# A change to a kernel

A Trainium2 kernel in raw Bass. Each change is traced through the code before it is run; then its result is given, and at the end why.

## The inputs

From the reference program:

~~~python
kernel_name = 'mk_xattn_ffn_d2_seqx_r8_fd5d6e'
~~~

The reference program's inputs, by name, type and shape:

~~~text
x: float32 [64, 64, 128]
ctx_1024: float32 [64, 64, 128]
mask_BxS2_fk1: float32 [64, 64]
mask_BxS2_if1: int32 [64, 64]
L0_xattn_Wq: float32 [128, 1024]
L0_xattn_Wkv: float32 [128, 2048]
L0_xattn_Wo: float32 [1024, 128]
L0_xattn_bo: float32 [128]
L0_ffn_gate_w: float32 [8, 128]
L0_ffn_W1: float32 [8, 192, 128]
L0_ffn_W2: float32 [8, 128, 96]
L0_ffn_Ws1: float32 [384, 128]
L0_ffn_Ws2: float32 [128, 192]
L1_xattn_Wq: float32 [128, 128]
L1_xattn_Wk: float32 [128, 128]
L1_xattn_Wv: float32 [128, 128]
L1_xattn_Wo: float32 [128, 128]
L1_xattn_bo: float32 [128]
L1_ffn_Wg: float32 [8, 128]
L1_ffn_W1: float32 [8, 341, 128]
L1_ffn_W2: float32 [8, 341, 128]
L1_ffn_W3: float32 [8, 128, 341]
~~~

## The kernel

This version passes the check below. Parts that the changes do not touch are left out, as marked.

~~~python
from contextlib import ExitStack
import numpy as np
import concourse.bass as bass
from concourse import mybir
F32 = mybir.dt.float32
F32R = mybir.dt.float32r
I32 = mybir.dt.int32
U32 = mybir.dt.uint32
ALU = mybir.AluOpType
ACT = mybir.ActivationFunctionType
AX_X = mybir.AxisListType.X
P = 128
B, S, D = 64, 64, 128
TOK = B * S
TILES = TOK // P
GROUPS = TILES // 2
GT = 2 * P
GB = GT // S
HEADS = 16
HP = HEADS // 2
# ... lines 21 to 23 left out
E = 8
# ... lines 25 to 33 left out
NT = 2 * TOK // P + E - 1
ROW = D + 2
# ... lines 36 to 39 left out
EPS = 1e-5
NEG = -1e30
MASK_TOL = 1e-8 + 1e-5
class Step:
    def __init__(self, first, reg=None, per=0):
        self.first, self.reg, self.per = first, reg, per
    def times(self, m, add=0):
        c = self.first * m + add
        return c if self.reg is None or not self.per * m else self.reg * (self.per * m) + c
    def plus(self, n):
        return Step(self.first + n, self.reg, self.per)
    def halved(self, add=0):
        c = (self.first + add) // 2
        return c if self.reg is None else self.reg * (self.per // 2) + c
    @property
    def parity(self):
        return self.first % 2
class Turn(Step):
# ... lines 58 to 60 left out
        self.bank = first % banks
    def earlier(self, add=0):
        c = self.first // self.banks + add
        return c if self.reg is None else self.reg * (self.per // self.banks) + c
class Slots:
    def __init__(self, base, sizes, has, first_body, last_body, banks):
        self.sizes, self.has, self.banks, self.before = sizes, has, banks, {}
        for g in range(first_body, last_body + 1):
            self.before[g] = base
            base += sum(n for k, n in sizes if has(g, k))
        self.end = base
        self.per_body = sum(n for _, n in sizes)
        assert 2 * self.per_body % banks == 0
    def turn(self, g, part, n=0):
        k = self.before[g.first] + n
        for name, size in self.sizes:
            if name == part:
                break
            if self.has(g.first, name):
                k += size
        return Turn(k, g.reg, self.per_body * g.per, self.banks)
def has_attn(g, part):
    return {"ln": 0 <= g + 2 < GROUPS, "X": 0 <= g + 1 < GROUPS, "QKa": 0 <= g + 1 < GROUPS,
            "QKb": 0 <= g + 1 < GROUPS, "Va": 0 <= g + 1 < GROUPS, "Vb": 0 <= g + 1 < GROUPS, "S": 0 <= g < GROUPS, "PTodd": 1 <= g <= GROUPS,
            "Wo": 1 <= g <= GROUPS, "tail": 1 <= g <= GROUPS, "PTeven": 0 <= g < GROUPS}[part]
def has_ffn(g, part):
# ... lines 87 to 120 stand in the diff
        v = load(tile, n) if load else None
        return lambda t: v[t.first - tile.first]
# ... lines 123 to 135 left out
def build(nc, x, ctxT, maskT, mask_rows, imask_rows, wa, woa, boa, wfa, wfo,
          wbg, wob, bob, wfb, wfbo, cosT, sinT, hm, vm, cz, rc, rows_d, y_d, out, upto=4):
    phases = range(min(upto, 3))
    with ExitStack() as ctx:
        def sb(name, shape, dt=F32):
            return ctx.enter_context(nc.sbuf_tensor(name, shape, dt))
        def ps(name, shape):
            return ctx.enter_context(nc.psum_tensor(name, shape, F32))
        def sem(name):
            return ctx.enter_context(nc.semaphore(name))
        xs = sb("xs", [P, TILES, D])
        ident = sb("ident", [P, P])
# ... lines 148 to 151 left out
        mhalf = sb("mhalf", [P, 2])
# ... lines 153 to 160 left out
        sml_h = sb("sml_h", [P, 5 * D + 2 * E], F32R)
        sml_l = sb("sml_l", [P, 5 * D + 2 * E], F32R)
# ... lines 163 to 166 left out
        xn = sb("xn", [P, 2, D])
# ... lines 168 to 171 left out
        xh = sb("xh", [P, 2, GT], F32R)
        xl = sb("xl", [P, 2, GT], F32R)
# ... lines 174 to 177 left out
        kT = sb("kT", [P, 2, HP, GT])
# ... lines 179 to 190 left out
        yT = sb("yT", [P, GT])
        lg = sb("lg", [P, 2, E])
        top = sb("top", [P, 2, E])
# ... lines 194 to 199 stand in the diff
        cum = sb("cum", [P, 2, 3, E])
        rankb = sb("rankb", [P, 2, E])
        prod = sb("prod", [P, 2, 2, E])
        slotf = sb("slotf", [P, 2, 2])
        slot = sb("slot", [P, 2, 4], I32)
# ... lines 205 to 219 left out
        oT1 = v[:, 1, 1, GT:2 * GT]
        hbuf = sm[:].rearrange("p a h q -> p (a h q)")[:, 0:4 * CH0].rearrange("p (n c) -> p n c", n=4)
        flat = pT[:].rearrange("p a h q -> p (a h q)")
# ... lines 223 to 232 stand in the diff
        yl = [t[:].rearrange("p a h t -> p (a h t)").rearrange("p (n c) -> p n c", n=TILES) for t in (qT, kT)]
        hT = qT[:, 0].rearrange("p h t -> p (h t)")[:, 0:1024].rearrange("p (n c) -> p n c", n=2)
        (rc_number, rc_first, rc_pad, rc_padnum, rc_edge, rc_upto, rc_tile, rc_unused, rc_before, rc_ones) = (
# ... lines 236 to 255 left out
        s.ln_stats = sem("ln_stats")
        s.var_ready = sem("var_ready")
        s.rstd_ready = sem("rstd_ready")
        s.xn_ready = sem("xn_ready")
# ... lines 260 to 289 left out
        s.dve_waited = sem("dve_waited")
        s.pool_waited = sem("pool_waited")
        s.gate_step = sem("gate_step")
        s.gate_exp_in = sem("gate_exp_in")
        s.gate_exp = sem("gate_exp")
# ... lines 295 to 304 stand in the diff
        s.scattered1 = sem("scattered1")
        s.counted = sem("counted")
# ... lines 307 to 324 left out
        def full(k):
            return ring_full[k.banks][k.bank]
        def free(k):
            return ring_free[k.banks][k.bank]
# ... lines 329 to 332 left out
        scattered = [s.scattered0, s.scattered1]
# ... lines 334 to 340 left out
        if upto < 4:
            wchunks = wchunks[:7]
# ... lines 343 to 353 stand in the diff
            return turn_of(ph, g, "Va", u) if u < 2 else turn_of(ph, g, "Vb", u - 2)
        block = ctx.enter_context(nc.Block())
        @block.sync
        def _(sp):
            def load_w(c):
                if c >= 2:
                    sp.wait_ge(s.w_split, c - 1)
                src, _, _, n = wchunks[c]
                sp.dma_start(wst[:, c % 2, 0:n], src).then_inc(w_landed[c % 2], 16)
            def loads(ph, g):
                if not has_attn(g.first, "ln"):
                    return
                p, a = g.parity, ph // 2 * GROUPS
                if g.first >= 0 or ph:
                    sp.wait_ge(s.cl_ready, g.times(1, a + 1))
                    sp.wait_ge(s.bias_ready, g.times(1, a + 1))
                sp.dma_start(cst[:, p, :], ctxT[:, bass.ds(g.times(GT, 2 * GT), GT)]).then_inc(ctx_in[p], 16)
                rows = mask_rows if ph == 0 else imask_rows
                dst = mrow[:, p, :] if ph == 0 else mrow[:, p, :].bitcast(I32)
                sp.dma_start(dst, rows[0:1, bass.ds(g.times(GT, 2 * GT), GT)].broadcast_to([P, GT])
                             ).then_inc(mrow_in[p], 16)
            xd = x.rearrange("(t p) d -> p t d", p=P)
            sp.dma_start(xs[:, 0:4, :], xd[:, 0:4, :]).then_inc(s.x_first, 16)
# ... lines 377 to 381 left out
            for dst, src in ((bo[0][:], boa), (bo[1][:], bob), (qmask[0:S, :], maskT), (qmask[S:P, :], maskT)):
                sp.dma_start(dst, src).then_inc(s.misc_in, 16)
            loads(0, Step(-1))
            sp.dma_start(xs[:, 4:TILES, :], xd[:, 4:TILES, :]).then_inc(s.x_rest, 16)
            load_w(4)
            load_w(5)
            for dst, src in ((ropec[:], cosT), (ropes[:], sinT), (headmask[:], hm), (causal[:], cz), (vmask[:], vm),
                             (wob_sb[:], wob), (w2a[:], wfo), (w2b[:], wfbo), (rcs[:], rc)):
# ... lines 390 to 404 stand in the diff
            sp.wait_ge(s.pads_stored, E * 16)
            def load_rows(j, base):
                if not has_expert(j.first, "U"):
                    return
                if j.first >= 4:
                    sp.wait_ge(s.e_numbered, j.times(1, -3))
                sp.dma_start(xt[:, j.first % 4, :], rows_d[bass.ds(base(j), P), :]).then_inc(row_in[j.first % 4], 16)
# ... lines 412 to 419 left out
            part = TILES // 4
# ... lines 421 to 431 left out
        def _(pool):
# ... lines 433 to 441 left out
            def rstd_of(ph, g):
                n = ph * GROUPS + 2
                pool.wait_ge(s.ln_stats, g.times(1, n + 1))
                pool.sem_inc(s.pool_waited, 1)
                nc.gpsimd.tensor_scalar(var[:, :], mv[:, :, 1], EPS, None, ALU.add).then_inc(s.var_ready, 1)
                pool.wait_ge(s.var_ready, g.times(1, n + 1))
                nc.gpsimd.tensor_tensor(rstd[:, :], var[:, :], mhalf[:, 0:2], ALU.pow).then_inc(s.rstd_ready, 1)
            def over_keys(t, p):
                return t[:, p, :].unsqueeze(2).broadcast_to([P, HEADS, S])
            def centre(tile, p):
                pool.wait_ge(s.maxed, tile + 1)
                t = sm[:, p].rearrange("p h (b k) -> p (h b) k", b=2)
                nc.gpsimd.tensor_tensor(t, t, over_keys(mx, p), ALU.subtract).then_inc(s.centred, 1)
            def normalise(tile, p):
                pool.wait_ge(s.sum_ready, tile + 1)
                t = sm[:, p].rearrange("p h (b k) -> p (h b) k", b=2)
                nc.gpsimd.tensor_tensor(t, t, over_keys(rinv, p), ALU.mult).then_inc(s.probs, 1)
            def attn_body(ph, g):
                f, n = g.first, ph // 2 * TILES
                if has_attn(f, "PTodd"):
# ... lines 462 to 467 stand in the diff
                    for u, dst in enumerate((qr, kT[:, (f + 1) % 2, 0, :])):
                        k = qk_turn(ph, g, u)
                        pool.wait_ge(free(k), k.earlier(1))
                        nc.gpsimd.tensor_tensor(dst, rope_t[:, 2 * u, :], rope_t[:, 2 * u + 1, :],
                                                ALU.add).then_inc(s.rope_done, 1)
                if has_attn(f, "S"):
# ... lines 474 to 489 stand in the diff
                            scatter(slot[:, b, 2 * t + k:2 * t + k + 1], rows[:, b, t, k, :], scattered[b])
            def expert_body(j, _):
                if has_expert(j.first, "Y"):
                    b = (j.first - 3) % 4
                    pool.wait_ge(s.e_copied, j.times(1, -2))
                    pool.sem_inc(s.pool_waited, 1)
                    nc.gpsimd.indirect_dma_start(y_d, bass.IndirectOffsetOnAxis(ap=idb[:, b:b + 1], axis=0),
# ... lines 497 to 506 stand in the diff
            run_tiles(pool, expert_body)
        @block.scalar
        def _(act):
            def take(k):
                act.wait_ge(full(k), k.earlier(1))
                return ST[:, k.bank, :]
            def copy(o, i):
                return nc.scalar.activation(o, i, ACT.Copy)
            def split_high(c):
                _, h, _, n = wchunks[c]
                act.wait_ge(w_landed[c % 2], 16 * (c // 2 + 1))
                copy(h, wst[:, c % 2, 0:n]).then_inc(s.w_high, 1)
            def x_high(ph, g):
                k = turn_of(ph, g, "X")
                copy(xh[:, (g.first + 1) % 2, :], take(k)[:, 0:GT]).then_inc(s.xh_ready, 1)
# ... lines 522 to 545 left out
            def attn_body(ph, g):
# ... lines 547 to 549 left out
                if has_attn(f, "X"):
                    b = (f + 1) % 2
                    x_high(ph, g)
                    act.wait_ge(ctx_in[b], g.plus(1).halved(a) * 16 + 16)
                    copy(ch[:, b, :], cst[:, b, :]).then_inc(s.ch_ready, 1)
# ... lines 555 to 558 left out
                if has_attn(f, "QKb") and ph == 0:
# ... lines 560 to 565 stand in the diff
                    values(g, 0)
                if has_attn(f, "Wo"):
                    k = turn_of(ph, g, "Wo")
                    nc.scalar.activation(yT[:, :], take(k)[:, 0:GT], ACT.Identity, bias=bo[ph // 2][:, 0:1]
                                         ).then_inc(free(k), 1)
                if has_attn(f, "Vb") and ph == 0:
                    values(g, 1)
# ... lines 573 to 578 stand in the diff
                f, lay = g.first, ph // 2
# ... lines 580 to 585 left out
                for j in range(nj):
# ... lines 587 to 592 left out
                    if has_ffn(f, "Tp" if j == 0 else "T0"):
# ... lines 594 to 596 left out
                            act.wait_ge(s.out_done, before)
# ... lines 598 to 611 stand in the diff
                    copy(xh[:, (f + 1) % 2, 0:P], take(EXPERT.turn(j, "X"))[:, 0:P]).then_inc(s.row_high, 1)
                if has_expert(f, "U"):
# ... lines 614 to 616 left out
                if has_expert(f, "H"):
# ... lines 618 to 620 left out
                    copy(hT[0:BL1, (f - 1) % 2, 0:BN1 * P], take(k)[0:BL1, 0:BN1 * P]).then_inc(free(k), 1)
            def gate_exp(lay, g):
                act.wait_ge(s.gate_exp_in, g.times(1, lay * GROUPS + 2))
                nc.scalar.activation(ex[:], ex[:], ACT.Exp).then_inc(s.gate_exp, 1)
            for c in range(2):
# ... lines 626 to 633 stand in the diff
            V = nc.vector
            def take(k):
                dve.wait_ge(full(k), k.earlier(1))
                return ST[:, k.bank, :]
            def split_low(c):
                _, h, l, n = wchunks[c]
                dve.wait_ge(s.w_high, c + 1)
                V.tensor_tensor(l, wst[:, c % 2, 0:n], h.bitcast(F32), ALU.subtract).then_inc(s.w_split, 1)
            def ln_stats(ph, g):
                f, n = g.first, ph * GROUPS + 2
                if f == -2:
                    if ph == 0:
                        dve.wait_ge(s.x_first, 16)
                    elif ph % 2:
                        last = turn_of(ph - 1, Step(GROUPS), "tail", 2 - (ph + 1) // 2)
                        dve.wait_ge(free(last), last.earlier(1))
                    else:
                        dve.wait_ge(s.x_added, TILES * (ph // 2) + 1)
                if f == 0 and ph == 0:
                    dve.wait_ge(s.x_rest, 16)
                for t in range(2):
                    V.bn_stats(stats[:, t, :], xs[:, bass.ds(g.times(2, 4 + t), 1), :].rearrange("p a d -> p (a d)")
                               ).then_inc(s.bn_done, 1)
                dve.wait_ge(s.bn_done, g.times(2, 2 * n + 2))
                dve.sem_inc(s.dve_waited, 1)
                V.bn_aggr(mv[:, 0, :], stats[:, 0, :])
                V.bn_aggr(mv[:, 1, :], stats[:, 1, :]).then_inc(s.ln_stats, 1)
            def ln_norm(ph, g):
# ... lines 662 to 672 stand in the diff
                k = turn_of(ph, g, "X")
                b = (g.first + 1) % 2
                dve.wait_ge(s.xh_ready, g.times(1, ph * GROUPS + 2))
                V.tensor_tensor(xl[:, b, :], take(k)[:, 0:GT], xh[:, b, :].bitcast(F32), ALU.subtract
                                ).then_inc(free(k), 1)
            def mask_and_max(ph, tile, g, p):
                b = g.parity
                dve.wait_ge(s.scores, tile + 1)
                dve.wait_ge(s.bias_ready, g.times(1, ph // 2 * GROUPS + 1))
                V.scalar_tensor_tensor(out=sm[:, p], in0=SC.rearrange("p a (h k) -> p (a h) k", h=4),
                                       scalar=float((DH0, DH1)[ph // 2]) ** -0.5,
                                       in1=bias[:, b, p * P:(p + 1) * P].unsqueeze(1).broadcast_to([P, HP, P]),
                                       op0=ALU.mult, op1=ALU.add).then_inc(s.masked, 1)
# ... lines 686 to 701 left out
            def masks(ph, g):
# ... lines 703 to 706 left out
                done = [0]
# ... lines 708 to 750 left out
            def attn_body(ph, g):
# ... lines 752 to 755 left out
                if has_attn(f, "X"):
                    x_low(ph, g)
                    dve.wait_ge(s.ch_ready, g.times(1, a + 2))
                    V.tensor_tensor(cl[:, b, :], cst[:, b, :], ch[:, b, :].bitcast(F32), ALU.subtract
# ... lines 760 to 765 stand in the diff
                    if ph == 0:
                        for u in range(4):
                            k = qk_turn(0, g, 2 * u + 1)
                            V.tensor_copy(kT[:, b, 2 * u:2 * u + 2, :], take(k).rearrange("p (h t) -> p h t", h=2)
                                          ).then_inc(free(k), 1)
                    else:
                        if f >= 0:
                            dve.wait_ge(s.rope_done, g.times(2, 2))
                        for u in range(2):
                            k = qk_turn(ph, g, u)
                            i = take(k)
                            for r, tab in enumerate((ropec, ropes)):
                                ins = V.tensor_tensor(
                                    rope_t[:, 2 * u + r, :].rearrange("p (b k) -> p b k", b=GB),
                                    i[:, r * GT:(r + 1) * GT].rearrange("p (b k) -> p b k", b=GB),
                                    tab[:, :].unsqueeze(1).broadcast_to([P, GB, S]), ALU.mult)
                            ins.then_inc(free(k), 1)
# ... lines 783 to 788 stand in the diff
                    sum_inverse(ph, g.times(2, n), g, 0)
                if has_attn(f, "Va"):
                    if ph == 0:
                        values(g, 0)
# ... lines 793 to 798 stand in the diff
                    values(g, 1)
                if has_attn(f, "tail"):
                    for u in range((2, 1)[ph // 2]):
                        k = turn_of(ph, g, "tail", u)
                        n_t = (1, 2)[ph // 2]
                        xg = xs[:, bass.ds(g.times(2, u - 2), n_t), :]
                        V.tensor_tensor(xg, take(k)[:, 0:n_t * D].rearrange("p (t d) -> p t d", t=n_t), xg, ALU.add
# ... lines 806 to 811 stand in the diff
                lay = ph // 2
                n0 = lay * GROUPS + 1
                k = turn_of(ph, g, "L")
                V.tensor_copy(lg[:], take(k)[:, 0:2 * E].rearrange("p (t e) -> p t e", t=2)
                              ).then_inc(free(k), 1)
                dve.wait_ge(free(k), k.earlier(1))
                dve.sem_inc(s.dve_waited, 1)
# ... lines 819 to 843 left out
            def gate_link(g, n0):
                done = [0]
                def step(ins):
                    done[0] += 1
                    ins.then_inc(s.gate_step, 1)
                    dve.wait_ge(s.gate_step, g.times(GATE_STEPS, n0 * GATE_STEPS + done[0]))
                return step
            def ffn_body(ph, g):
# ... lines 852 to 858 left out
                for j in range(nj):
# ... lines 860 to 878 left out
                    if (j == 1 and has_ffn(f, "Tp")) or (j == cn + 1 and has_ffn(f, "T0")):
# ... lines 880 to 882 left out
                        V.tensor_tensor(xt, AO[:, 1 if j == 1 else 0, 0:D], xt, ALU.add).then_inc(s.x_added, 1)
                    if f >= 0 and has_ffn(f, "X") and j == 1:
                        step = gate_top(ph, g)
                    if f >= 0 and has_ffn(f, "X") and j == 2:
                        gate_weights(ph, g, step)
                    if has_ffn(f, "ln") and j == 0:
# ... lines 889 to 914 stand in the diff
                    step(ins)
                    V.tensor_tensor(ex2[:], top[:, :, 0:2], top[:, :, 0:1].broadcast_to([P, 2, 2]), ALU.subtract
                                    ).then_inc(s.route_exp_in, 1)
# ... lines 918 to 921 left out
                    step(V.tensor_tensor(hot[:], iota8[:, :].unsqueeze(1).unsqueeze(1).broadcast_to([P, 2, 2, E]),
                                         topf[:, :, 0:2].unsqueeze(3).broadcast_to([P, 2, 2, E]), ALU.is_equal))
# ... lines 924 to 946 stand in the diff
                def step(ins):
                    done[0] += 1
                    ins.then_inc(s.table_step, 1)
                    dve.wait_ge(s.table_step, done[0])
# ... lines 951 to 978 left out
            def expert_body(j, _):
# ... lines 980 to 995 left out
                if has_expert(f, "U"):
# ... lines 997 to 1002 left out
                    V.scalar_tensor_tensor(out=hbuf[:, f % 4, 0:CH1], in0=GY[:, f % 2, 512:512 + CH1],
                                           scalar=xt[:, f % 4, D:D + 1], in1=ub[:, f % 2, 0:CH1],
                                           op0=ALU.mult, op1=ALU.mult).then_inc(s.e_hidden, 1)
            def add_places():
                part = TILES // 4
                for c in range(4):
                    dve.wait_ge(y_in[c], 32)
                    for k in range(2):
                        xc = xs[:, c * part:(c + 1) * part, :]
                        V.tensor_tensor(xc, xc, yl[k][:, c * part:(c + 1) * part, :], ALU.add).then_inc(s.added, 1)
                        dve.wait_ge(s.added, 2 * c + k + 1)
            dve.sem_inc(s.x_added, 1)
# ... lines 1015 to 1017 left out
            dve.wait_ge(s.misc_in, MISC)
# ... lines 1019 to 1030 stand in the diff
        @block.tensor
        def _(pe):
            T = nc.tensor
            def bank(k):
                if k.reg is not None or k.first >= k.banks:
                    pe.wait_ge(free(k), k.earlier())
                return ST[:, k.bank, :]
            def taken(k):
                pe.wait_ge(free(k), k.earlier(1))
            def waited():
                pe.sem_inc(s.pe_waited, 1)
            def split_product(o, wh, wl, mh, ml):
                T.matmul(o, wh, ml, start=True, stop=False)
                T.matmul(o, wh, mh, start=False, stop=False)
                return T.matmul(o, wl, mh, start=False, stop=True)
            def turn_x(ph, g):
                k = turn_of(ph, g, "X")
# ... lines 1048 to 1055 stand in the diff
                for u in turns:
                    k = qk_turn(ph, g, u)
# ... lines 1058 to 1060 left out
                    if u == 1:
                        pe.wait_ge(s.cl_ready, g.times(1, ph // 2 * GROUPS + 2))
# ... lines 1063 to 1149 left out
            def project_out(ph, g):
# ... lines 1151 to 1162 left out
                ins.then_inc(full(k), 1)
            def turn_back(ph, g):
                taken(turn_of(ph, g, "Wo"))
                for t in range(2):
                    if ph == 0 or t == 0:
                        k = turn_of(ph, g, "tail", t)
                        o = bank(k)
                    a = 0 if ph == 0 else t * P
# ... lines 1171 to 1176 stand in the diff
                    turn_x(ph, g)
                if has_attn(f, "S"):
# ... lines 1179 to 1186 left out
                    project_v(ph, g, (0, 1))
                if has_attn(f, "PTodd"):
# ... lines 1189 to 1194 stand in the diff
                    project_out(ph, g)
                if has_attn(f, "Vb") and ph == 0:
                    project_v(ph, g, (1,))
                if has_attn(f, "PTeven"):
# ... lines 1199 to 1204 stand in the diff
                k = turn_of(ph, g, "L")
                o = bank(k)
                taken(turn_of(ph, g, "X"))
                b, a = (g.first + 1) % 2, 5 * D + ph // 2 * E
                for t in range(2):
                    ins = split_product(o[:, t * E:(t + 1) * E], xh[:, b, t * P:(t + 1) * P], xl[:, b, t * P:(t + 1) * P],
                                        sml_h[:, a:a + E], sml_l[:, a:a + E])
                ins.then_inc(full(k), 1)
            def ffn_body(ph, g):
# ... lines 1214 to 1255 left out
            pe.wait_ge(s.w_split, 4)
            for ph in phases:
# ... lines 1258 to 1278 stand in the diff
                    k = EXPERT.turn(j, "X")
                    o = bank(k)
                    b = (f + 1) % 4
                    pe.wait_ge(row_in[b], Turn(f + 1, j.reg, j.per, 4).earlier(1) * 16)
                    T.transpose(o[:, 0:P], xt[:, b, 0:D], ident[:, :]).then_inc(full(k), 1)
# ... lines 1284 to 1293 left out
                if has_expert(f, "H"):
# ... lines 1295 to 1299 left out
                    ins.then_inc(full(k), 1)
# ... lines 1301 to 1310 left out
            def experts(tile, n):
                _, r = nc.values_load_multi_w_load_instructions(
                    tab_e[0:1, bass.ds(tile.times(1), n)], engines=[mybir.EngineType.PE], min_val=0,
# ... lines 1314 to 1320 stand in the diff
NAMES = ("x ctx_1024 mask_BxS2_fk1 mask_BxS2_if1 L0_xattn_Wq L0_xattn_Wkv L0_xattn_Wo L0_xattn_bo L0_ffn_gate_w "
         "L0_ffn_W1 L0_ffn_W2 L0_ffn_Ws1 L0_ffn_Ws2 L1_xattn_Wq L1_xattn_Wk L1_xattn_Wv L1_xattn_Wo L1_xattn_bo "
# ... lines 1323 to 1366 left out
def kernel(**inputs):
# ... lines 1368 to 1375 left out
    rows_d = nc.dram_tensor("rows_d", (E * REG, ROW), F32, kind="Internal").ap()
    y_d = nc.dram_tensor("y_d", (YROWS, D), F32, kind="Internal").ap()
# ... lines 1378 to 1380 left out
~~~

## The check

Each version is built for the chip and then run in the instruction-level simulator with its race detector on. The run must end, and the outputs must be finite and agree with the reference within bounds. A version can fail by a data race, a semaphore race, a deadlock, NaN or inf, wrong values, a read of memory that it has not written, or a refusal by the build. The simulator fills memory that was never written with NaN and refuses most reads of bytes that still belong to an earlier tile.

## Change 1, to the kernel above

~~~diff
--- before.py
+++ after.py
@@ -87,34 +87,38 @@
     return {"ln": 0 <= g + 2 < GROUPS, "X": 0 <= g + 1 < GROUPS, "Tp": 1 <= g <= GROUPS,
             "T0": 0 <= g < GROUPS, "L": 0 <= g + 1 < GROUPS, "T": 0 <= g < GROUPS}[part]
 def has_route(g, part):
-    return 0 <= g + 2 < GROUPS if part == "ln" else 0 <= g + 1 < GROUPS
+    gates, ranks = 0 <= g - 2 < GROUPS, 0 <= g - 3 < GROUPS
+    return {"gates": gates, "ranks": ranks, "Xr": gates, "LR": gates or ranks}[part]
+def has_attn_route(g, part):
+    return has_route(g, part) if part in ("Xr", "LR") else has_attn(g, part)
 def has_expert(j, part):
     return {"X": 0 <= j + 1 < NT, "U": 0 <= j < NT, "H": 0 <= j - 1 < NT, "O": 0 <= j - 2 < NT,
             "Y": 0 <= j - 3 < NT}[part]
 RING = (4, 2)
+LAST_BODY = (GROUPS, GROUPS, GROUPS + 2)
+LOOP_FIRST, LOOP_PAIRS = (1, 1, 5), (6, 6, 4)
 SLOTS = []
 for _ph in range(3):
     _lay = _ph // 2
     if _ph % 2 == 0:
         _sizes = [("X", 1), ("QKa", (6, 2)[_lay]), ("PTodd", 2), ("QKb", (2, 0)[_lay]), ("Va", (2, 1)[_lay]),
-                  ("Wo", 1), ("Vb", (2, 0)[_lay]), ("PTeven", 2), ("tail", (2, 1)[_lay])]
+                  ("Xr", _lay), ("Wo", 1), ("Vb", (2, 0)[_lay]), ("PTeven", 2), ("tail", (2, 1)[_lay]), ("LR", _lay)]
     else:
         _sizes = [("X", 1), ("Tp", 1), ("T0", 1), ("L", 1), ("T", 2 * CHN0 - 2)]
-    SLOTS.append(Slots(SLOTS[_ph - 2].end if _lay else 0, _sizes, (has_attn, has_ffn)[_ph % 2], -2, GROUPS,
-                       RING[_ph % 2]))
-ROUTE = Slots(SLOTS[1].end, [("X", 1), ("L", 1), ("R", 1)], has_route, -2, GROUPS, RING[1])
-EXPERT = Slots(ROUTE.end, [("X", 1), ("H", 1)], has_expert, -1, NT + 2, RING[1])
-LOOP_FIRST, LOOP_PAIRS = 1, 6
+    SLOTS.append(Slots(SLOTS[_ph - 2].end if _lay else 0, _sizes, (has_attn_route, has_ffn)[_ph % 2], -2,
+                       LAST_BODY[_ph], RING[_ph % 2]))
+EXPERT = Slots(SLOTS[1].end, [("X", 1), ("H", 1)], has_expert, -1, NT + 2, RING[1])
 TILE_FIRST, TILE_UNROLL = 5, 8
 TILE_TURNS = (NT - 1 - TILE_FIRST) // TILE_UNROLL
 TILE_END = TILE_FIRST + TILE_TURNS * TILE_UNROLL
-def run_bodies(eng, first, body):
-    for g in range(first, LOOP_FIRST):
+def run_bodies(eng, first, body, ph):
+    start, pairs = LOOP_FIRST[ph], LOOP_PAIRS[ph]
+    for g in range(first, start):
         body(Step(g))
-    with eng.Fori(0, LOOP_PAIRS) as i:
+    with eng.Fori(0, pairs) as i:
         for p in range(2):
-            body(Step(LOOP_FIRST + p, i, 2))
-    for g in range(LOOP_FIRST + 2 * LOOP_PAIRS, GROUPS + 1):
+            body(Step(start + p, i, 2))
+    for g in range(start + 2 * pairs, LAST_BODY[ph] + 1):
         body(Step(g))
 def run_tiles(eng, body, load=None):
     def values(tile, n):
@@ -194,6 +198,10 @@
         topi = sb("topi", [P, 2, E], U32)
         topf = sb("topf", [P, 2, E])
         rcs = sb("rcs", [P, RC_END])
+        stats_r = sb("stats_r", [P, 2, 6])
+        mv_r = sb("mv_r", [P, 2, 2])
+        var_r = sb("var_r", [P, 2])
+        rstd_r = sb("rstd_r", [P, 2])
         ex2 = sb("ex2", [P, 2, 2])
         hot = sb("hot", [P, 2, 2, E])
         both = sb("both", [P, 2, E])
@@ -223,10 +231,10 @@
         th = flat[:, 0:2 * CH0].rearrange("p (n c) -> p n c", n=2)
         ub = kT[:, 0].rearrange("p h t -> p (h t)")[:, 0:2 * CH0].rearrange("p (n c) -> p n c", n=2)
         vf = v[:].rearrange("p a b c -> p (a b c)")
-        rows = vf[:, 0:8 * ROW].rearrange("p (b t k c) -> p b t k c", b=2, t=2, k=2)
+        rows = kT[:, 0].rearrange("p h t -> p (h t)")[:, GT:GT + 8 * ROW].rearrange("p (b t k c) -> p b t k c", b=2, t=2, k=2)
         xt = vf[:, 8 * ROW:12 * ROW].rearrange("p (n c) -> p n c", n=4)
         yb = vf[:, 12 * ROW:12 * ROW + 4 * D].rearrange("p (n c) -> p n c", n=4)
-        padr = vf[:, 12 * ROW + 4 * D:20 * ROW + 4 * D].rearrange("p (e c) -> p e c", e=E)
+        padr = kT[:, 1].rearrange("p h t -> p (h t)")[:, GT:GT + 8 * ROW].rearrange("p (e c) -> p e c", e=E)
         cmp = flat[:, 2 * CH0:2 * CH0 + NTAB * (E + 7)]
         tj, te, tb, used, alt, tab_e, tab_b = (cmp[:, NTAB * (E + i):NTAB * (E + i + 1)] for i in range(7))
         tab_e, tab_b = tab_e.bitcast(I32), tab_b.bitcast(I32)
@@ -295,10 +303,17 @@
         s.w_ready = sem("w_ready")
         s.stored = sem("stored")
         s.pads_zero = sem("pads_zero")
+        s.r_bn_done = sem("r_bn_done")
+        s.r_stats = sem("r_stats")
+        s.r_var = sem("r_var")
+        s.r_rstd = sem("r_rstd")
+        s.r_xn_ready = sem("r_xn_ready")
+        s.r_xh_ready = sem("r_xh_ready")
         s.choices = sem("choices")
         s.route_exp_in = sem("route_exp_in")
         s.route_exp = sem("route_exp")
         s.route_step = sem("route_step")
+        s.place_step = sem("place_step")
         s.rows_ready = sem("rows_ready")
         s.rows_copied = sem("rows_copied")
         s.scattered0 = sem("scattered0")
@@ -343,11 +358,11 @@
         def chunks_at(ph, g):
             if ph == 0 and g in (-2, 0):
                 return [2, 3] if g else [4, 5, 6]
-            if ph == 2 and g in (14, 15, 16) and upto == 4:
-                return [7 + 2 * (g - 14), 8 + 2 * (g - 14)]
+            if ph == 2 and g in (-2, -1, 0):
+                return [11 + 2 * g, 12 + 2 * g]
             return []
         def turn_of(ph, g, part, n=0):
-            return (SLOTS + [ROUTE])[ph].turn(g, part, n)
+            return SLOTS[ph].turn(g, part, n)
         def qk_turn(ph, g, u):
             return turn_of(ph, g, "QKa", u) if u < 6 else turn_of(ph, g, "QKb", u - 6)
         def v_turn(ph, g, u):
@@ -390,15 +405,17 @@
                 sp.dma_start(dst, src).then_inc(s.later_in, 16)
             loads(0, Step(0))
             load_w(6)
-            run_bodies(sp, 1, lambda g: loads(0, g))
+            run_bodies(sp, 1, lambda g: loads(0, g), 0)
             if upto > 2:
                 if upto == 4:
                     load_w(7)
                     load_w(8)
-                run_bodies(sp, -2, lambda g: loads(2, g))
-                if upto == 4:
-                    for c in range(9, 13):
-                        load_w(c)
+                for g in range(-2, 1):
+                    loads(2, Step(g))
+                    if g >= -1:
+                        load_w(2 * g + 11)
+                        load_w(2 * g + 12)
+                run_bodies(sp, 1, lambda g: loads(2, g), 2)
             sp.wait_ge(s.tables, 1)
             for p in range(2):
                 sp.wait_ge(scattered[p], GROUPS // 2 * 4 * 16)
@@ -462,6 +479,8 @@
                     normalise(g.times(2, n - 1), 1)
                 if has_attn(f, "ln"):
                     rstd_of(ph, g)
+                if ph and has_route(f, "gates"):
+                    rstd_r_of(g)
                 if has_attn(f, "S"):
                     centre(g.times(2, n), 0)
                 if has_attn(f, "X") and ph == 2:
@@ -474,16 +493,22 @@
                     normalise(g.times(2, n), 0)
                 if has_attn(f, "S"):
                     centre(g.times(2, n + 1), 1)
+                if ph:
+                    scatter_rows(g)
             def scatter(index, row, done):
                 nc.gpsimd.indirect_dma_start(rows_d, bass.IndirectOffsetOnAxis(ap=index, axis=0), row, None
                                              ).then_inc(done, 16)
-            def route_body(g):
-                if has_route(g.first, "ln"):
-                    rstd_of(3, g)
-                if has_route(g.first, "X"):
-                    b = (g.first + 1) % 2
-                    pool.wait_ge(s.rows_copied, g.times(1, 2))
-                    pool.wait_ge(s.rows_ready, g.times(1, 2))
+            def rstd_r_of(g):
+                pool.wait_ge(s.r_stats, g.times(1, -1))
+                pool.sem_inc(s.pool_waited, 1)
+                nc.gpsimd.tensor_scalar(var_r[:, :], mv_r[:, :, 1], EPS, None, ALU.add).then_inc(s.r_var, 1)
+                pool.wait_ge(s.r_var, g.times(1, -1))
+                nc.gpsimd.tensor_tensor(rstd_r[:, :], var_r[:, :], mhalf[:, 0:2], ALU.pow).then_inc(s.r_rstd, 1)
+            def scatter_rows(g):
+                if has_route(g.first, "ranks"):
+                    b = (g.first - 3) % 2
+                    pool.wait_ge(s.rows_copied, g.times(1, -2))
+                    pool.wait_ge(s.rows_ready, g.times(1, -2))
                     pool.sem_inc(s.pool_waited, 1)
                     for t in range(2):
                         for k in range(2):
@@ -497,10 +522,9 @@
                                                  yb[:, b, :], None).then_inc(e_stored[b], 16)
             for ph in phases:
                 if ph % 2 == 0:
-                    run_bodies(pool, -2, lambda g: attn_body(ph, g))
+                    run_bodies(pool, -2, lambda g: attn_body(ph, g), ph)
                 else:
-                    run_bodies(pool, -2, lambda g: rstd_of(ph, g) if has_ffn(g.first, "ln") else None)
-            run_bodies(pool, -2, route_body)
+                    run_bodies(pool, -2, lambda g: rstd_of(ph, g) if has_ffn(g.first, "ln") else None, ph)
             pool.wait_ge(s.pads_ready, 1)
             for e in range(E):
                 scatter(padi[:, e:e + 1], padr[:, e, :], s.pads_stored)
@@ -560,6 +584,8 @@
                     queries(g, (3,))
                 if has_attn(f, "PTodd"):
                     out_high(ph, g.times(2, n - 1), 1)
+                if ph and has_route(f, "gates"):
+                    route_high(g)
                 if has_attn(f, "S"):
                     exp(g.times(2, n), 0)
                 if has_attn(f, "Va") and ph == 0:
@@ -573,6 +599,8 @@
                 if has_attn(f, "PTeven"):
                     probs_turned(ph, g, "PTeven", 0)
                     out_high(ph, g.times(2, n), 0)
+                if ph and has_route(f, "gates"):
+                    route_exp(g)
                 for c in chunks_at(ph, f if g.reg is None else None):
                     split_high(c)
             def ffn_body(ph, g):
@@ -598,14 +626,14 @@
                         copy(hT[0:bl, (j + 1) % 2, 0:bn * P], i[0:bl, 0:bn * P]).then_inc(free(turned), 1)
                     if j == 2 and has_ffn(f, "X") and f >= 0:
                         gate_exp(lay, g)
-            def route_body(g):
-                b = (g.first + 1) % 2
-                if has_route(g.first, "X"):
-                    x_high(3, g)
-                    act.wait_ge(s.xn_ready, g.times(1, 3 * GROUPS + 2))
-                    copy(rows[:, b, :, 1, 0:D], rows[:, b, :, 0, 0:D]).then_inc(s.rows_copied, 1)
-                    act.wait_ge(s.route_exp_in, g.times(1, 2))
-                    nc.scalar.activation(ex2[:], ex2[:], ACT.Exp).then_inc(s.route_exp, 1)
+            def route_high(g):
+                b = g.parity
+                copy(xh[:, b, :], take(turn_of(2, g, "Xr"))[:, 0:GT]).then_inc(s.r_xh_ready, 1)
+                act.wait_ge(s.r_xn_ready, g.times(1, -1))
+                copy(rows[:, b, :, 1, 0:D], rows[:, b, :, 0, 0:D]).then_inc(s.rows_copied, 1)
+            def route_exp(g):
+                act.wait_ge(s.route_exp_in, g.times(1, -1))
+                nc.scalar.activation(ex2[:], ex2[:], ACT.Exp).then_inc(s.route_exp, 1)
             def expert_body(j, _):
                 f = j.first
                 if has_expert(f, "X"):
@@ -626,8 +654,7 @@
                 split_high(c)
             act.wait_ge(s.misc_in, MISC)
             for ph in phases:
-                run_bodies(act, -2, lambda g: (attn_body, ffn_body)[ph % 2](ph, g))
-            run_bodies(act, -2, route_body)
+                run_bodies(act, -2, lambda g: (attn_body, ffn_body)[ph % 2](ph, g), ph)
             run_tiles(act, expert_body)
         @block.vector
         def _(dve):
@@ -662,11 +689,8 @@
                 n = ph * GROUPS + 2
                 dve.wait_ge(s.rstd_ready, g.times(1, n + 1))
                 dve.wait_ge(s.ln_stats, g.times(1, n + 1))
-                if ph == 3 and g.first >= 0:
-                    b = g.parity
-                    dve.wait_ge(scattered[b], g.halved() * 64 + 64)
                 for t in range(2):
-                    ins = V.tensor_scalar(rows[:, g.parity, t, 0, 0:D] if ph == 3 else xn[:, t, :], xs[:, bass.ds(g.times(2, 4 + t), 1), :].rearrange("p a d -> p (a d)"),
+                    ins = V.tensor_scalar(xn[:, t, :], xs[:, bass.ds(g.times(2, 4 + t), 1), :].rearrange("p a d -> p (a d)"),
                                           mv[:, t, 0:1], rstd[:, t:t + 1], ALU.subtract, ALU.mult)
                 ins.then_inc(s.xn_ready, 1)
             def x_low(ph, g):
@@ -760,6 +784,8 @@
                                     ).then_inc(s.cl_ready, 1)
                 if has_attn(f, "ln"):
                     ln_stats(ph, g)
+                if ph and has_route(f, "gates"):
+                    route_stats(g)
                 if has_attn(f, "S"):
                     mask_and_max(ph, g.times(2, n), g, 0)
                 if has_attn(f, "X"):
@@ -783,6 +809,8 @@
                     masks(ph, g)
                 if has_attn(f, "ln"):
                     ln_norm(ph, g)
+                if ph and has_route(f, "gates"):
+                    route_norm(g)
                 if has_attn(f, "PTodd"):
                     out_low(ph, g.times(2, n - 1), 1)
                 if has_attn(f, "S"):
@@ -793,6 +821,8 @@
                     else:
                         place_values(g)
                         place_queries(g)
+                if ph and has_route(f, "gates"):
+                    route_low(g)
                 if has_attn(f, "S"):
                     mask_and_max(ph, g.times(2, n + 1), g, 1)
                 if has_attn(f, "Vb") and ph == 0:
@@ -806,6 +836,8 @@
                                         ).then_inc(free(k), 1)
                 if has_attn(f, "PTeven"):
                     out_low(ph, g.times(2, n), 0)
+                if ph and has_route(f, "LR"):
+                    route(g)
                 for c in chunks_at(ph, f if g.reg is None else None):
                     split_low(c)
             def gate_top(ph, g):
@@ -889,26 +921,58 @@
                         ln_stats(ph, g)
                     if has_ffn(f, "ln") and j == 1:
                         ln_norm(ph, g)
-            ROUTE_STEPS = 11
-            def route_link(g):
+            PLACE_STEPS, ROUTE_STEPS = 2, 8
+            def route_link(counter, steps, g, ahead):
                 done = [0]
                 def step(ins):
                     done[0] += 1
-                    ins.then_inc(s.route_step, 1)
-                    dve.wait_ge(s.route_step, g.times(ROUTE_STEPS, ROUTE_STEPS + done[0]))
+                    ins.then_inc(counter, 1)
+                    dve.wait_ge(counter, g.times(steps, ahead * steps + done[0]))
                 return step, done
-            def route_body(g):
+            def route_stats(g):
+                for t in range(2):
+                    V.bn_stats(stats_r[:, t, :], xs[:, bass.ds(g.times(2, t - 4), 1), :].rearrange("p a d -> p (a d)")
+                               ).then_inc(s.r_bn_done, 1)
+                dve.wait_ge(s.r_bn_done, g.times(2, -2))
+                dve.sem_inc(s.dve_waited, 1)
+                V.bn_aggr(mv_r[:, 0, :], stats_r[:, 0, :])
+                V.bn_aggr(mv_r[:, 1, :], stats_r[:, 1, :]).then_inc(s.r_stats, 1)
+            def route_norm(g):
+                b = g.parity
+                dve.wait_ge(s.r_rstd, g.times(1, -1))
+                dve.wait_ge(s.r_stats, g.times(1, -1))
+                if g.first >= 4:
+                    dve.wait_ge(scattered[b], g.halved(-2) * 64)
+                for t in range(2):
+                    ins = V.tensor_scalar(rows[:, b, t, 0, 0:D],
+                                          xs[:, bass.ds(g.times(2, t - 4), 1), :].rearrange("p a d -> p (a d)"),
+                                          mv_r[:, t, 0:1], rstd_r[:, t:t + 1], ALU.subtract, ALU.mult)
+                ins.then_inc(s.r_xn_ready, 1)
+            def route_low(g):
+                k = turn_of(2, g, "Xr")
+                b = g.parity
+                dve.wait_ge(s.r_xh_ready, g.times(1, -1))
+                V.tensor_tensor(xl[:, b, :], take(k)[:, 0:GT], xh[:, b, :].bitcast(F32), ALU.subtract).then_inc(free(k), 1)
+            def route(g):
                 f = g.first
-                b = (f + 1) % 2
-                if has_route(f, "X"):
-                    x_low(3, g)
-                if has_route(f, "ln"):
-                    ln_stats(3, g)
-                if has_route(f, "X"):
-                    step, done = route_link(g)
-                    k = turn_of(3, g, "L")
-                    V.tensor_copy(lg[:], take(k)[:, 0:2 * E].rearrange("p (t e) -> p t e", t=2)).then_inc(free(k), 1)
-                    dve.wait_ge(free(k), k.earlier(1))
+                k = turn_of(2, g, "LR")
+                i = take(k)
+                if has_route(f, "gates"):
+                    ins = V.tensor_copy(lg[:], i[:, 0:2 * E].rearrange("p (t e) -> p t e", t=2))
+                if has_route(f, "ranks"):
+                    ins = V.tensor_tensor(rankb[:], i[:, 2 * E:4 * E].rearrange("p (t e) -> p t e", t=2),
+                                          rc_first.unsqueeze(1).broadcast_to([P, 2, E]), ALU.add)
+                ins.then_inc(free(k), 1)
+                dve.wait_ge(free(k), k.earlier(1))
+                if has_route(f, "ranks"):
+                    step, done = route_link(s.place_step, PLACE_STEPS, g, -3)
+                    step(V.tensor_tensor(prod[:], hot[:], rankb[:].unsqueeze(2).broadcast_to([P, 2, 2, E]), ALU.mult))
+                    step(V.tensor_reduce(slotf[:], prod[:], AX_X, ALU.add))
+                    V.tensor_copy(slot[:, 1 - g.parity, :], slotf[:].rearrange("p t k -> p (t k)")).then_inc(s.rows_ready, 1)
+                    assert done[0] == PLACE_STEPS
+                if has_route(f, "gates"):
+                    b = g.parity
+                    step, done = route_link(s.route_step, ROUTE_STEPS, g, -2)
                     dve.sem_inc(s.dve_waited, 1)
                     for t in range(2):
                         ins = V.max(top[:, t, :], lg[:, t, :])
@@ -924,23 +988,13 @@
                     step(V.tensor_tensor(both[:], hot[:, :, 0, :], hot[:, :, 1, :], ALU.add))
                     step(V.tensor_tensor(cum[:, b, 1, :], cum[:, 1 - b, 2, :], both[:, 0, :], ALU.add))
                     V.tensor_tensor(cum[:, b, 2, :], cum[:, b, 1, :], both[:, 1, :], ALU.add).then_inc(s.choices, 1)
-                    dve.wait_ge(s.route_exp, g.times(1, 2))
+                    V.tensor_copy(rows[:, b, :, :, D + 1],
+                                  rc_number.rearrange("p (t k) -> p t k", k=2)[:, bass.ds(g.times(2, -4), 2), :])
+                    dve.wait_ge(s.route_exp, g.times(1, -1))
                     step(V.tensor_reduce(gs[:, :], ex2[:], AX_X, ALU.add))
                     step(V.reciprocal(gr[:, :], gs[:, :]))
                     V.scalar_tensor_tensor(out=rows[:, b, :, :, D], in0=ex2[:], scalar=0.5,
                                            in1=gr[:, :].unsqueeze(2).broadcast_to([P, 2, 2]), op0=ALU.mult, op1=ALU.mult)
-                    V.tensor_copy(rows[:, b, :, :, D + 1],
-                                  rc_number.rearrange("p (t k) -> p t k", k=2)[:, bass.ds(g.times(2, 2), 2), :])
-                if has_route(f, "ln"):
-                    ln_norm(3, g)
-                if has_route(f, "X"):
-                    k = turn_of(3, g, "R")
-                    step(V.tensor_tensor(rankb[:], take(k)[:, 0:2 * E].rearrange("p (t e) -> p t e", t=2),
-                                         rc_first.unsqueeze(1).broadcast_to([P, 2, E]), ALU.add))
-                    dve.sem_inc(free(k), 1)
-                    step(V.tensor_tensor(prod[:], hot[:], rankb[:].unsqueeze(2).broadcast_to([P, 2, 2, E]), ALU.mult))
-                    step(V.tensor_reduce(slotf[:], prod[:], AX_X, ALU.add))
-                    V.tensor_copy(slot[:, b, :], slotf[:].rearrange("p t k -> p (t k)")).then_inc(s.rows_ready, 1)
                     assert done[0] == ROUTE_STEPS
             def make_tables():
                 done = [0]
@@ -1019,12 +1073,12 @@
             for ph in phases:
                 if ph == 1:
                     dve.wait_ge(s.later_in, LATER)
-                run_bodies(dve, -2, lambda g: (attn_body, ffn_body)[ph % 2](ph, g))
-            V.memset(cum[:], 0.0)
-            V.memset(padr[:], 0.0).then_inc(s.pads_zero, 1)
-            dve.wait_ge(s.pads_zero, 1)
-            V.tensor_copy(padr[:, :, D + 1], rc_padnum).then_inc(s.pads_zero, 1)
-            run_bodies(dve, -2, route_body)
+                if ph == 2:
+                    V.memset(cum[:], 0.0)
+                    V.memset(padr[:], 0.0).then_inc(s.pads_zero, 1)
+                    dve.wait_ge(s.pads_zero, 1)
+                    V.tensor_copy(padr[:, :, D + 1], rc_padnum).then_inc(s.pads_zero, 1)
+                run_bodies(dve, -2, lambda g: (attn_body, ffn_body)[ph % 2](ph, g), ph)
             make_tables()
             run_tiles(dve, expert_body)
             add_places()
@@ -1048,8 +1102,7 @@
                 o = bank(k)
                 pe.wait_ge(s.xn_ready, g.times(1, ph * GROUPS + 2))
                 for t in range(2):
-                    i = xn[:, t, :] if ph < 3 else rows[:, (g.first + 1) % 2, t, 0, 0:D]
-                    ins = T.transpose(o[:, t * P:(t + 1) * P], i, ident[:, :])
+                    ins = T.transpose(o[:, t * P:(t + 1) * P], xn[:, t, :], ident[:, :])
                 ins.then_inc(full(k), 1)
             def project_qk(ph, g, turns):
                 b = (g.first + 1) % 2
@@ -1171,6 +1224,31 @@
                     ins = T.transpose(o[:, a:a + P], yT[:, t * P:(t + 1) * P], ident[:, :])
                     if ph == 0 or t == 1:
                         ins.then_inc(full(k), 1)
+            def turn_rows(g):
+                k = turn_of(2, g, "Xr")
+                o = bank(k)
+                pe.wait_ge(s.r_xn_ready, g.times(1, -1))
+                for t in range(2):
+                    ins = T.transpose(o[:, t * P:(t + 1) * P], rows[:, g.parity, t, 0, 0:D], ident[:, :])
+                ins.then_inc(full(k), 1)
+            def route(g):
+                f, b = g.first, g.parity
+                k = turn_of(2, g, "LR")
+                o = bank(k)
+                if has_route(f, "ranks"):
+                    pe.wait_ge(s.choices, g.times(1, -2))
+                    for t in range(2):
+                        a = (2 + t) * E
+                        T.matmul(o[:, a:a + E], rc_before, both[:, t, :], start=True, stop=False)
+                        ins = T.matmul(o[:, a:a + E], rc_ones, cum[:, 1 - b, 1, :] if t else cum[:, b, 2, :],
+                                       start=False, stop=True)
+                if has_route(f, "gates"):
+                    taken(turn_of(2, g, "Xr"))
+                    a = 5 * D + E
+                    for t in range(2):
+                        ins = split_product(o[:, t * E:(t + 1) * E], xh[:, b, t * P:(t + 1) * P],
+                                            xl[:, b, t * P:(t + 1) * P], sml_h[:, a:a + E], sml_l[:, a:a + E])
+                ins.then_inc(full(k), 1)
             def attn_body(ph, g):
                 f = g.first
                 if has_attn(f, "X"):
@@ -1189,6 +1267,8 @@
                     weight_values(ph, g, "PTodd", g.plus(-1), 1)
                 if has_attn(f, "S"):
                     scores(ph, g, 1)
+                if ph and has_route(f, "gates"):
+                    turn_rows(g)
                 if has_attn(f, "Va") and ph == 0:
                     project_v(ph, g, (0,))
                 if has_attn(f, "Wo"):
@@ -1199,6 +1279,8 @@
                     turn_probs(ph, g, "PTeven", g, 0)
                 if has_attn(f, "tail"):
                     turn_back(ph, g)
+                if ph and has_route(f, "LR"):
+                    route(g)
                 if has_attn(f, "PTeven"):
                     weight_values(ph, g, "PTeven", g, 0)
             def logits(ph, g):
@@ -1258,21 +1340,7 @@
                 if ph == 1:
                     pe.wait_ge(s.w_split, 7)
                     pe.wait_ge(s.later_in, LATER)
-                run_bodies(pe, -2, lambda g: (attn_body, ffn_body)[ph % 2](ph, g))
-            def route_body(g):
-                if not has_route(g.first, "X"):
-                    return
-                b = (g.first + 1) % 2
-                turn_x(3, g)
-                logits(3, g)
-                k = turn_of(3, g, "R")
-                o = bank(k)
-                pe.wait_ge(s.choices, g.times(1, 2))
-                for t in range(2):
-                    T.matmul(o[:, t * E:(t + 1) * E], rc_before, both[:, t, :], start=True, stop=False)
-                    prev = cum[:, b, 1, :] if t else cum[:, 1 - b, 2, :]
-                    ins = T.matmul(o[:, t * E:(t + 1) * E], rc_ones, prev, start=False, stop=True)
-                ins.then_inc(full(k), 1)
+                run_bodies(pe, -2, lambda g: (attn_body, ffn_body)[ph % 2](ph, g), ph)
             def expert_body(j, expert):
                 f = j.first
                 if has_expert(f, "X"):
@@ -1314,7 +1382,7 @@
                     max_val=E - 1, skip_runtime_bounds_check_because="the table holds numbers of experts")
                 return r
             pe.wait_ge(s.w_split, 13)
-            run_bodies(pe, -2, route_body)
+            pe.wait_ge(s.choices, GROUPS)
             T.matmul(AO[:, 0, 0:E], rc_ones, cum[:, (GROUPS - 1) % 2, 2, :], start=True, stop=True).then_inc(s.counted, 1)
             pe.wait_ge(s.tables, 1)
             run_tiles(pe, expert_body, experts)
~~~

### Trace

1. Hunks in order.
- Slots: `has_route` becomes gates (group g-2) and ranks (group g-3). The ROUTE ring goes; "Xr" and "LR" join phase 2. `LAST_BODY`, `LOOP_FIRST` and `LOOP_PAIRS` become per phase, and EXPERT starts at `SLOTS[1].end`.
- Buffers: `stats_r`, `mv_r`, `var_r`, `rstd_r` are new. `rows` moves from v to kT[:,0], `padr` to kT[:,1].
- Semaphores: `r_bn_done`, `r_stats`, `r_var`, `r_rstd`, `r_xn_ready`, `r_xh_ready`, `place_step`.
- Weights: chunks 7 to 12 are split in phase 2 bodies -2, -1, 0, with SP loads to match.
- Pool: `rstd_r_of`, `scatter_rows`. ACT: `route_high`, `route_exp`. DVE: `route_stats`, `route_norm`, `route_low`, `route`, and the memsets move to the start of phase 2. PE: `turn_rows`, `route`, and a wait on `choices`.

2. Loop and ring arithmetic. GROUPS = 16. Phase 2 runs bodies -2..4, then 4 pairs 5..12, then 13..18. In 5..12 every part is present (ln holds to g=13, ranks from g=3), so the trips are uniform. Phase 2 sizes sum to 1+2+2+0+1+1+1+0+2+1+1 = 12. A pair takes 24 turns, a multiple of 4, so banks are fixed per trip. The removed ROUTE ring used 16*3 = 48 turns of ring 2, an even number, and EXPERT now follows phase 1's count directly. Consistent.

3. Does PE fill in turn order? Turns in a body: X0, QKa 1-2, PTodd 3-4, Va 5, Xr 6, Wo 7, PTeven 8-9, tail 10, LR 11. PE issues `turn_rows` after `scores(ph, g, 1)`, then Wo, PTeven, `turn_back`, `route`. This agrees as far as printed; the inner lines of the first part are left out.

4. Are group g-2's xs rows final at `route_stats(g)`? The tail in body g writes `g.times(2, u - 2)`, group g-1, so group g-2 was added in body g-1. For same-engine visibility, body 2 reads group 0, added in body 1, which has no LR. Between them `ln_stats(2, 2)` issues bn_stats and waits `bn_done`. The VectorE queue is strict FIFO, so that later instruction's completion covers the add. From body 3 the wait `dve.wait_ge(free(k), k.earlier(1))` in the previous body's `route` also covers it, and bodies 14 to 17, after ln has ended, rest on that one. Ordered.

5. Counts. Body 2: `r_bn_done` 2*2-2 = 2, `r_stats` 1, `r_rstd` 1. Body 9 gives 16 and 8; body 17 gives 32 and 16. `route_step` waits 8(g-2)+done. Printed steps fell from 11 by rankb, prod and slotf to 8, and place has 2. `rc_number` columns 2g-4 and xs tiles 2g-4+t match group g-2.

6. Scatter against rewriting rows. `scatter_rows(g)` uses b=(g-3)%2 and waits `rows_copied`, `rows_ready` >= g-2; body 3 needs 1 and 1. `rows_copied` reached 1 in body 2, `rows_ready` in body 3 from `slot[:, 1 - g.parity, :]`, which is slot[:,0], the same b. Body 4's `route_norm` waits scattered[0] >= (4-2)//2*64 = 64: four scatters of 16. Body 5 waits scattered[1] >= 64 from body 4; body 17 waits 7*64, from bodies 4,6,..,16. No later scatter on that semaphore can be out, since it needs DVE to go on. SP's final 8*64 matches.
Slot reuse: body 18 writes slot[:,1], last read by body 16's scatter; body 17's wait on scattered[1] covers it.

7. Ranks one body late: are both, cum and hot still the old group's? In body g PE waits `choices` >= g-2, i.e. group g-3, and reads cum[:,b,2] (group g-4) and cum[:,1-b,1] (group g-3). DVE rewrites both, hot and cum only after `take(k)` on LR, which follows those matmuls, and the ranks part reads hot before the gates part. For g=3, cum[:,1,2] is group 0's predecessor only if parity matches: group 0 was gated in body 2 with b=0, prior cum[:,1,2] = 0, and body 3 has b=1. It matches.

8. LR's PSUM bank holds two rank groups at 2E..4E and two gate groups at 0..2E. Each start=True clears bits over the whole bank. The Trainium skill's PSUM page says only bits go, not data, and only groups open together suffer. Each group ends before the next starts, so the sums stay.

9. xh and xl reuse. `route_high(g)` writes xh[g%2], last read by body g-1's QK product (in bodies 16 and 17, by body g-2's LR). It takes Xr, transposed later on PE, and matmuls complete in program order. Body g+1's `x_high` writes the same half after `turn_x(g+1)`, which follows LR(g). `route_low` takes Xr likewise, and LR waits `taken(Xr)`, so both halves are ready.

10. Can the new order deadlock? ACT holds `exp(2n, 0)` behind `route_high`, which needs Xr, which needs `route_norm`. DVE reaches that before the `sum_inverse` of tile 2n, so needs no `exp(2n, 0)`; the odd tile's exp, which its first `sum_inverse` needs, stands before `route_high` on ACT. Pool's `rstd_r_of` precedes `centre`, needing only `r_stats`, issued before `mask_and_max`. PE reaches Xr after scores 1, which needs only tile 2n's mask. At the body's end PE issues LR before PTeven's products; DVE does `out_low` then `route`; ACT does `out_high` then `route_exp`. Pool's scatter needs that `route` and the `rows_copied` of body g-1. No cycle.

11. Ring reuse: tail 10 needs Xr's bank free (`route_low`, before tail on DVE); LR 11 needs Wo free; next body's first PTodd needs LR free. All are reached earlier.

12. Weight chunks. 11+2g gives 7, 9, 11. SP: load 7 and 8, loads(-2), loads(-1), load 9 (w_split 8) and 10 (9), loads(0), 11, 12. Chunks 7 and 8 are split in body -2, which needs no context rows; body -1's X uses group 0, issued before load 9. Body 1 needs loads(0), issued before load 11. No cycle. The chunk destinations are left out; whether an earlier write meets a live phase 2 buffer cannot be read here.

13. kT aliasing. Phase 2's printed write to kT is `kT[:, (f + 1) % 2, 0, :]`, flat 0..255 of each half. `rows` and `padr` take 256..1295 of 2048, disjoint. `ub` overlaps rows only in the expert part, reached after SP's waits on scattered and `pads_stored`. padr's memset comes after phase 1 on DVE; phase 0's readers of kT are long done. `rows` has every column written: 0..D-1 by DVE and ACT, D and D+1 in `route`.

14. End: PE's `choices` >= 16 comes from body 17, cum[:,1,2], matching (GROUPS-1)%2. AO's last readers in body 16 precede it through `r_xh_ready` of body 17. Expert writes to ST wait on row loads behind `tables`, after all ring-4 takes.

15. Weighing. No printed line yields a fault. The riskiest new access is `route_norm` rewriting rows while scatters may read them, closed by `dve.wait_ge(scattered[b], g.halved(-2) * 64)`. The remaining doubt is the unseen destination of chunks 7 to 12. The forecast is a pass.

Verdict before the run: it passes the check (chance of passing: 82 in 100).

### Result

The version passed the check.

## Why change 1 passed

A near version failed with a data race:

~~~text
RaceCondition: Single-core race (core 0)
WRITE(kT) without proper synchronization with prior op READ(kT) that updates scattered0 to 16, but this WRITE only waited on scattered0 >= 0. The prior op is SDMA packets on SWDGE queue 0 (qPoolDynamic) engines 0,1,2,3,4,5,6,7,8,9,10,11,12,13,14,15 (#0 on engine 0).
Prior Instruction I-656 :  PL DMACopy out=[dt.float32@rows_d_set:[[130, 33792], [1, 130]]] in=[dt.float32@kT_set+256:[[4096, 128], [1, 130]], dt.int32@slot_set:[[8, 128], [1, 1]], R[Pool_last_index_654]] queue=qPoolDynamic mode=Copy oob_is_err=True cce_op=AluOpType.bypass single_packet=False ant_dge_precooked=False  update:S[scattered0]+=16
[cut]
~~~

From that version to this one:

~~~diff
--- before.py
+++ after.py
@@ -97,5 +97,5 @@
 RING = (4, 2)
 LAST_BODY = (GROUPS, GROUPS, GROUPS + 2)
-LOOP_FIRST, LOOP_PAIRS = (1, 1, 3), (6, 6, 5)
+LOOP_FIRST, LOOP_PAIRS = (1, 1, 5), (6, 6, 4)
 SLOTS = []
 for _ph in range(3):
@@ -943,5 +943,5 @@
                 dve.wait_ge(s.r_stats, g.times(1, -1))
                 if g.first >= 4:
-                    dve.wait_ge(scattered[b], g.halved(-4) * 64)
+                    dve.wait_ge(scattered[b], g.halved(-2) * 64)
                 for t in range(2):
                     ins = V.tensor_scalar(rows[:, b, t, 0, 0:D],
~~~

The change rewrites `rows[:, b]` every second body while Pool's indirect DMAs may still be reading it. Body 3 scatters group 0 from parity 0, and body 4's `route_norm` writes the same half.

`dve.wait_ge(scattered[b], g.halved(-2) * 64)` keeps it right. Body 4 waits for (4-2)//2*64 = 64, all four scatters of 16. Body 6 waits for 128 and body 17 for 448. No later scatter on that semaphore can be issued until DVE goes on, so only those landed transfers can meet the count. That a full count means landed data is the DMA skill page's rule.

The near version had `g.halved(-4)`, so body 4 waited for 0. Its message says so: a write to kT that "only waited on scattered0 >= 0", against a scatter reading `kT_set+256`, where `rows` begins. The write is not named; it is likely `route_norm`'s `tensor_scalar` in body 4.

`LOOP_FIRST` matters too. With start 3, the guard `if g.first >= 4` is decided once, at build, for each of the two loop steps. The step with first = 3 serves bodies 3, 5, 7, 9 and 11, so those got no wait on `scattered[1]`. Start 5 puts the wait in both steps. The offset repaired alone, start left at 3: not run.

On a chip. No chip run of this version is shown, and a pass in the simulator leaves that open.

The trace in hindsight. The forecast was right. Step 6 decided it: it counted 64 for bodies 4 and 5 and 7*64 for body 17, and those recount. Step 2 found the trips of 5..12 uniform but did not tie start 5 to `g.first >= 4`, a second gap in the near version, read from its code and not reported by the message. Step 3 and the scores claim in step 10 rested partly on left-out lines, as did step 12's open doubt about where chunks 7 to 12 are written; the pass settles these for the simulator only.

To carry over. When a DMA's source buffer becomes a slot reused inside a rolled loop, compute the reuse wait for the first body that reuses the slot, and check that any build-time guard on it holds for the first value of every loop step.
